# A change to a kernel

A Trainium2 kernel in raw Bass. Each change is traced through the code before it is run; then its result is given, and at the end why.

## The inputs

From the reference program:

~~~python
kernel_name = 'mk_adaln_d2_jaxref_r4_5ddfe7'
~~~

The reference program's inputs, by name, type and shape:

~~~text
L0_attn_x: float32 [16, 512, 256]
L0_attn_Wk: float32 [256, 256]
L0_attn_Wq: float32 [256, 256]
L0_attn_Wv: float32 [256, 256]
L0_attn_Wu: float32 [256, 256]
L0_attn_kln_w: float32 [16]
L0_attn_kln_b: float32 [16]
L0_attn_qln_w: float32 [16]
L0_attn_qln_b: float32 [16]
L0_ffn_w1_w: float32 [1024, 256]
L0_ffn_w1_s: float32 [1024]
L0_ffn_w2_w: float32 [1024, 256]
L0_ffn_w2_s: float32 [1024]
L0_ffn_h1_w: float32 [1024, 1024]
L0_ffn_h1_s: float32 [1024]
L0_ffn_h2_w: float32 [1024, 1024]
L0_ffn_h2_s: float32 [1024]
L0_ffn_w3_w: float32 [256, 1024]
L0_ffn_w3_s: float32 [256]
L0_c: float32 [16, 256]
L0_wmod: float32 [256, 1536]
L1_attn_W_in: float32 [256, 1024]
L1_attn_W_xproj: float32 [512, 96]
L1_attn_W_dt: float32 [64, 512]
L1_attn_b_dt: float32 [512]
L1_attn_A_log: float32 [512, 16]
L1_attn_D: float32 [512]
L1_attn_W_out: float32 [512, 256]
L1_ffn_weight: float32 [256, 256]
L1_ffn_bias: float32 [256]
L1_c: float32 [16, 256]
L1_wmod: float32 [256, 1536]
~~~

## The kernel

This version passes the check below. Parts that the changes do not touch are left out, as marked.

~~~python
from collections import namedtuple
from contextlib import ExitStack
import numpy as np
import concourse.bass as bass
from concourse import mybir
F32 = mybir.dt.float32
F32R = mybir.dt.float32r
I32 = mybir.dt.int32
ALU = mybir.AluOpType
ACT = mybir.ActivationFunctionType
AX = mybir.AxisListType
P = 128
D = 256
DC = D // P
T = 512
TT = T // P
HEADS = 16
HS = D // HEADS
HC = P // HS
HID = 1024
HM = HID // P
DI = 512
IM = DI // P
NS = 16
RANK = 64
FT = HM // 2 + 2 * HM + D // P
LN_EXP = "natural_log_exp_and_others"
BC2 = RANK + 2 * NS
QB = 32
# ... lines 30 to 36 left out
SA, CA, GA, SB, CB, GB = (DC * i for i in range(6))
Norm = namedtuple("Norm", "number outs")
Pass = namedtuple("Pass", "b att fin pre ffn nxt first before")
def build(nc, a, y_fm, x2_store=None):
    B = a["x_fm"].shape[0] - 1
    ctx = ExitStack()
    with ctx:
        def sb(name, shape, dt=F32):
            return ctx.enter_context(nc.sbuf_tensor(name, shape, dt))
        def sem(name):
            s = ctx.enter_context(nc.semaphore(name))
            sems.append(s)
            return s
        sems = []
        ident = sb("ident", [P, P])
        mean_mat = sb("mean_mat", [P, P])
# ... lines 53 to 59 left out
        win = sb("win", [P, DC, 2 * DI])
        wxp = sb("wxp", [P, IM, P])
        wdt = sb("wdt", [P, DI])
        wout = sb("wout", [P, IM, D])
        wdq = sb("wdq", [P, DC, D])
        bc_sel = sb("bc_sel", [P, 2 * NS], F32R)
# ... lines 66 to 70 left out
        ffb = sb("ffb", [P, DC])
        bdt_neg = sb("bdt_neg", [P, IM])
        a_neg = sb("a_neg", [P, IM, NS])
        d_skip = sb("d_skip", [P, IM])
        qkw = sb("qkw", [P, 8])
        eps = sb("eps", [P, 1])
        mod = [sb("mod0", [P, 6 * DC, B + 1]), sb("mod1", [P, 6 * DC, B])]
# ... lines 78 to 81 left out
        g3 = sb("g3", [P, DC])
        gbias = sb("gbias", [P, DC])
        xn = sb("xn", [P, DC, T])
        xa = sb("xa", [P, DC, T])
        xb = sb("xb", [P, DC, T])
        xc = sb("xc", [P, DC, T])
# ... lines 88 to 90 left out
        wraw = sb("wraw", [P, 2, HM * P])
# ... lines 92 to 96 left out
        ln_x = sb("ln_x", [P, DC, T])
        ln_s = sb("ln_s", [P, DC, T])
        h_ln = sb("h_ln", [P, DC, T])
# ... lines 100 to 104 left out
        b_rows = sb("b_rows", [P, 2, T])
        hb = sb("hb", [P, 8, T])
# ... lines 107 to 114 left out
        REST = 7168
        h3 = part(0, DC, T)
        dt = part(1024, IM, T)
        u = part(3072, IM, T)
        acc = part(5120, IM, T)
# ... lines 120 to 129 left out
        PAIR = 2 * D // QB
        q_y, q_p, q_t1, q_t2, = (part(REST + 16384 + 512 * i, PAIR, QB) for i in range(4))
        z_s = part(REST + 16384, IM, T)
        xd_rows = part(REST + 18432, 2, PAIR, QB)
        x_dbl = part(REST + 15360, T)
        xd_t = part(REST + 18432, DC, T)
# ... lines 136 to 140 left out
        bc_parts = sb("bc_parts", [P, T], F32R)
        ps = ctx.enter_context(nc.psum_tensor("ps", [P, 8, 512], F32))
        def bank(i):
            return ps[:, i, :]
        loaded = sem("loaded")
        set_pe, set_act, set_dve, set_pool = (sem(f"set_{e}") for e in ("pe", "act", "dve", "pool"))
        x_loaded = sem("x_loaded")
        stored = sem("stored")
        mod_ready = sem("mod_ready")
        ln_mean, ln_cent, ln_sq, ln_var, ln_log, ln_rstd, ln_norm, ln_out = (
            sem(n) for n in ("ln_mean", "ln_cent", "ln_sq", "ln_var", "ln_log", "ln_rstd", "ln_norm", "ln_out"))
        f_mean, f_cent, f_sq, f_var, f_log, f_rstd, f_norm = (
            sem(n) for n in ("f_mean", "f_cent", "f_sq", "f_var", "f_log", "f_rstd", "f_norm"))
        next_mod, next_mean_done, next_cent, next_sq, next_var_done, next_ln, next_rstd_ready, next_norm = (
            sem(n) for n in ("next_mod", "next_mean_done", "next_cent", "next_sq", "next_var_done", "next_ln", "next_rstd_ready", "next_norm"))
        qk_done, v_done, qk_squared, qk_summed, qk_logged, qk_rstd_ready, v_copied, qk_normed = (
            sem(n) for n in ("qk_done", "v_done", "qk_squared", "qk_summed", "qk_logged", "qk_rstd_ready", "v_copied", "qk_normed"))
        pads_clear, ones_set, ver_even, ver_odd = (sem(n) for n in ("pads_clear", "ones_set", "ver_even", "ver_odd"))
        s_done, max_ready, max_turned, q_shifted, st_done, exp_done, p_masked, pv_done = (
            sem(n) for n in ("s_done", "max_ready", "max_turned", "q_shifted", "st_done", "exp_done", "p_masked", "pv_done"))
        o_copied, o_summed, o_logged, o_inverted, o_normed, att_out, att_added = (
            sem(n) for n in ("o_copied", "o_summed", "o_logged", "o_inverted", "o_normed", "att_out", "att_added"))
        w_loaded = [sem(f"w_loaded{i}") for i in range(3)]
        raw_loaded = [sem(f"raw_loaded{i}") for i in range(2)]
        hi_stored = [sem(f"hi_stored{i}") for i in range(3)]
        stage_loaded = [sem(f"stage_loaded{i}") for i in range(3)]
        w_rounded, w_split, w_measured, flag_turned = (sem(n) for n in ("w_rounded", "w_split", "w_measured", "flag_turned"))
        up_done, gate_ready, gated_up, up_rounded, mid_done, gelu_done, hid_split, ffn_added = (
            sem(n) for n in ("up_done", "gate_ready", "gated_up", "up_rounded", "mid_done", "gelu_done", "hid_split", "ffn_added"))
        h_rounded, h_split, att_in = (sem(n) for n in ("h_rounded", "h_split", "att_in"))
        xp_done, xp_copied, xd_done, xd_copied, xd_split, dt_done, dt_min, dt_exp, dt_log, dt_ready, u_ready, acc_init = (
            sem(n) for n in ("xp_done", "xp_copied", "xd_done", "xd_copied", "xd_split", "dt_done", "dt_min", "dt_exp", "dt_log",
                             "dt_ready", "u_ready", "acc_init"))
        b_spread, c_spread, a_ready, b_ready, scanned, y_ready, acc_done = (
            sem(n) for n in ("b_spread", "c_spread", "a_ready", "b_ready", "scanned", "y_ready", "acc_done"))
        tail_cols, tail_b, tail_c, tail_a, tail_u, tail_scanned, tail_y, tail_acc = (
            sem(n) for n in ("tail_cols", "tail_b", "tail_c", "tail_a", "tail_u", "tail_scanned", "tail_y", "tail_acc"))
        head_b, head_c, head_a, head_u, head_scanned, head_y, head_acc = (
            sem(n) for n in ("head_b", "head_c", "head_a", "head_u", "head_scanned", "head_y", "head_acc"))
        b_by_pool, b_copied = sem("b_by_pool"), sem("b_copied")
        tail_copied, tail_by_pool, head_copied, head_by_pool = (
            sem(n) for n in ("tail_copied", "tail_by_pool", "head_copied", "head_by_pool"))
        z_done, z_copied, z_ready, gated, out_done, out_added = (
# ... lines 184 to 189 stand in the diff
            for c in range(DC):
                mm = pe.matmul(bank(bk), mean_mat[:, :], src[:, c, :], start=(c == 0), stop=(c == DC - 1))
            mm.then_inc(ln_mean, 1)
        def pe_var(pe, k, bk):
            pe.wait_ge(ln_sq, k.number)
            for c in range(DC):
                mm = pe.matmul(bank(bk), mean_mat[:, :], ln_s[:, c, :], start=(c == 0), stop=(c == DC - 1))
            mm.then_inc(ln_var, 1)
        def dve_centre(dve, src, k, bk):
            dve.wait_ge(ln_mean, k.number)
            dve.wait_ge(ln_out, k.outs)
            dve.tensor_tensor(ln_x[:, :, :], src[:, :, :], bcast_c(bank(bk)), ALU.subtract).then_inc(ln_cent, 1)
        def dve_scale(dve, k, bk):
            dve.wait_ge(ln_rstd, k.number)
            dve.tensor_tensor(ln_x[:, :, :], ln_x[:, :, :], bcast_c(bank(bk)), ALU.mult).then_inc(ln_norm, 1)
        def act_square(act, k):
            act.wait_ge(ln_cent, k.number)
            act.wait_ge(ln_norm, k.number - 1)
            act.activation(ln_s[:, :, :], ln_x[:, :, :], ACT.Square).then_inc(ln_sq, 1)
        def act_rstd(act, k, bk):
            act.wait_ge(ln_var, k.number)
            act.activation(ln_s[:, 0, :], bank(bk), ACT.Ln, bias=eps[:, 0:1]).then_inc(ln_log, 1)
            act.wait_ge(ln_log, k.number)
            act.activation(bank(bk), ln_s[:, 0, :], ACT.Exp, scale=-0.5).then_inc(ln_rstd, 1)
        def act_affine(act, dst, k, m, scale, shift):
            act.wait_ge(ln_norm, k.number)
            for c in range(DC):
                act.activation(dst[:, c, :], ln_x[:, c, :], ACT.Identity, bias=m[:, shift + c:shift + c + 1],
                               scale=m[:, scale + c:scale + c + 1]).then_inc(ln_out, 1)
        QN = 13
        Q_POOL = (3, 12)
        def quant(eng, rows, G, own, n, i):
# ... lines 222 to 224 left out
            if i == 0:
                ins = eng.tensor_reduce(q_am[:, 0:G], rows, AX.X, ALU.max, apply_absolute_value=True)
# ... lines 227 to 268 left out
        with nc.Block() as block:
            n_set = len(SETUP_LOADS) + 10
            @block.sync
            def _(sp):
# ... lines 273 to 287 left out
            def _(act):
# ... lines 289 to 300 left out
            def _(pe):
# ... lines 302 to 310 left out
                for r in range(DC):
                    rows = ffw.rearrange("p a b -> p (a b)")
# ... lines 313 to 316 left out
            def _(pool):
                pool.memset(eps[:, :], LN_EPS).then_inc(set_pool, 1)
            @block.vector
            def _(dve):
# ... lines 321 to 324 left out
                G = DC * 2 * D // HS
# ... lines 326 to 360 left out
        TAIL, HEAD, POOL_B = 4, 2, 1
        SPREAD, FA, FB = 5, 7, 6
        BACK_N = 2 * P
# ... lines 364 to 406 left out
                def _(pe):
                    pe.wait_ge(w_measured, FT + 1)
                    pe.transpose(bank(0)[0:1, 0:P], rest_col[:, :], ident[:, :]).then_inc(flag_turned, 1)
# ... lines 410 to 486 left out
        def pair_of(v, h):
            return v[:, 2 * h:2 * h + 2, :]
# ... lines 489 to 543 left out
            def tail_add(j, h):
                if fin:
                    pool.wait_ge(tail_y, since(tail_y, IM * j + 2 * h + 2))
                    if j >= 1:
                        pool.wait_ge(tail_acc, since(tail_acc, IM * (j - 1) + 2 * h + 2))
                    pool.tensor_tensor(pair_of(acc, h), pair_of(acc, h), pair_of(hb, h), ALU.add).then_inc(tail_acc, 2)
# ... lines 550 to 921 left out
            def x_proj():
                if pre:
                    pe.wait_ge(xp_copied, since(xp_copied, IM))
                    for m in range(IM):
                        mm = pe.matmul(bank(FB), wxp[:, m, :], xp[:, m, :], start=(m == 0), stop=(m == IM - 1))
                    mm.then_inc(xd_done, 1)
# ... lines 928 to 1272 left out
            def copy_b(n):
                if pre:
                    act.wait_ge(b_spread, since(b_spread, n - HEAD + 1))
                    act.wait_ge(head_by_pool, since(head_by_pool, 2 * min(HEAD, n - HEAD + 1)))
                    act.wait_ge(b_by_pool, since(b_by_pool, POOL_B * max(0, n - HEAD - 1)))
                    act.activation(b_rows[:, n % 2, :], bank(0), ACT.Copy).then_inc(b_copied, 1)
# ... lines 1279 to 1357 left out
            def square(i):
                if att:
                    act.wait_ge(qk_done, since(qk_done, i + 1))
                    if i >= 2:
                        act.wait_ge(qk_summed, since(qk_summed, i - 1))
                    act.activation(qk_sq[:, i % 2, :], bank(QK_BANK[i]), ACT.Square, scale=1.0 / float(np.sqrt(HS))).then_inc(qk_squared, 1)
# ... lines 1364 to 1397 left out
            def gate_silu(m):
                if pre:
                    act.wait_ge(z_done, since(z_done, m + 1))
                    if fin:
                        act.wait_ge(quantised, since(quantised, 2 * QN))
                    act.activation(z_s[:, m, :], bank(2 + m % 2), ACT.Silu).then_inc(z_ready, 1)
# ... lines 1404 to 1423 left out
            def copy_bc():
                if pre:
                    act.wait_ge(xd_done, since(xd_done, 1))
                    if fin:
                        act.wait_ge(tail_c, since(tail_c, TAIL))
                    act.activation(bc_parts[:, :], bank(FB), ACT.Copy).then_inc(xd_copied, 1)
            def dt_bias(m):
                if pre:
                    act.wait_ge(dt_done, since(dt_done, m + 1))
                    if fin:
                        act.wait_ge(tail_a, since(tail_a, IM * TAIL))
                    act.activation(dt[:, m, :], bank((FA, FB)[m % 2]), ACT.Relu, bias=bdt_neg[:, m:m + 1], scale=-1.0).then_inc(dt_min, 1)
            def softplus():
                if pre:
                    act.wait_ge(dt_min, since(dt_min, IM))
                    act.activation(dt, dt, ACT.Exp, scale=-1.0).then_inc(dt_exp, 1)
                    act.wait_ge(dt_exp, since(dt_exp, 1))
                    act.activation(dt, dt, ACT.Ln, bias=1.0).then_inc(dt_log, 1)
# ... lines 1442 to 1459 left out
            def skip(m):
                if pre:
                    if fin:
                        act.wait_ge(out_done, since(out_done, DC))
                    act.wait_ge(xp_copied, since(xp_copied, m + 1))
                    act.activation(acc[:, m, :], xp[:, m, :], ACT.Identity, scale=d_skip[:, m:m + 1]).then_inc(acc_init, 1)
# ... lines 1466 to 1669 left out
        def vector_pass(dve, p):
# ... lines 1671 to 1721 left out
            def tail_out(j, h):
                if fin:
                    dve.wait_ge(tail_c, since(tail_c, j + 1))
                    dve.wait_ge(tail_scanned, since(tail_scanned, IM * j + 2 * h + 2))
                    dve.tensor_tensor(pair_of(hb, h), pair_of(hb, h), spread(), ALU.mult).then_inc(tail_y, 2)
# ... lines 1727 to 1857 left out
            def split_bc():
                if pre:
                    dve.wait_ge(xd_copied, since(xd_copied, 2))
                    dve.tensor_tensor(bc_parts[BC2:P, :], bank(FB)[BC2:P, :], bc_parts[BC2:P, :].bitcast(F32), ALU.subtract).then_inc(xd_split, 1)
            def clip_dt():
                if pre:
                    dve.wait_ge(dt_log, since(dt_log, 1))
                    dve.tensor_scalar(dt, dt, 0.001, 0.1, ALU.max, ALU.min).then_inc(dt_ready, 1)
            def out_add(m):
                if fin:
                    dve.wait_ge(out_done, since(out_done, m + 1))
                    dve.wait_ge(rotated, since(rotated, 0))
                    dve.scalar_tensor_tensor(xc[:, m, :], bank((FA, FB)[m]), m2[:, GA + m:GA + m + 1], xc[:, m, :], ALU.mult,
                                             ALU.add).then_inc(out_added, 1)
# ... lines 1872 to 1883 left out
            def ff_add(m):
                if fin:
                    dve.wait_ge(ff_done, since(ff_done, m + 1))
                    dve.scalar_tensor_tensor(xc[:, m, :], bank((FA, FB)[m]), m2[:, GB + m:GB + m + 1], xc[:, m, :], ALU.mult,
                                             ALU.add).then_inc(ff_added, 1)
# ... lines 1889 to 2039 left out
            times_c(10, 0)
            next_centre()
            times_c(10, 1)
            times_b(11, 0)
            scan(11, 0)
            next_scale()
            times_b(11, 1)
            times_c(11, 0)
            ffn_add(0)
            ffn_add(1)
            scan(11, 1)
            times_c(11, 1)
        def run(passes):
            with nc.Block() as block:
                @block.sync
                def _(sp):
                    for p in passes:
                        sync_pass(sp, p)
                    for p in passes:
                        finish(sp, p)
                @block.gpsimd
                def _(pool):
                    for p in passes:
                        gpsimd_pass(pool, p)
                @block.tensor
                def _(pe):
                    for p in passes:
                        tensor_pass(pe, p)
                @block.scalar
                def _(act):
                    for p in passes:
                        scalar_pass(act, p)
                @block.vector
                def _(dve):
                    for p in passes:
                        vector_pass(dve, p)
        def turn_over():
            with nc.Block() as block:
# ... lines 2078 to 2083 stand in the diff
                pool.memset(xb[:, :, :], 0.0).then_inc(set_pool, 1)
                pool.wait_ge(set_pool, 2)
        with nc.Block() as block:
            @block.gpsimd
            def _(pool):
                pool.memset(mod[0][:, :, B:B + 1], 0.0).then_inc(set_pool, 1)
                pool.wait_ge(set_pool, 3)
            @block.scalar
            def _(act):
                act.preload_act_table_set(LN_EXP)
        has_rest = None
        run([Pass(-1, False, False, False, False, True, False, ())])
        turn_over()
        run([Pass(0, True, False, False, False, False, True, ())])
        has_rest = find_flag()
        feed = Pass(0, False, False, False, True, True, False, ())
        whole_0 = Pass(0, True, False, False, True, True, False, ())
        run([feed, Pass(1, True, False, True, True, True, False, (whole_0,))])
        turn_over()
        with nc.Fori(0, (B - 2) // 7) as turn:
            steady = []
            for i in range(7):
# ... lines 2106 to 2113 stand in the diff
    return np.ascontiguousarray(v.reshape(-1, P).T)
def kernel(**inputs):
    import concourse.bacc as _bacc
    from concourse.bass_utils import run_bass_kernel_spmd as _run
    g = {k: np.asarray(v) for k, v in inputs.items()}
    x = g["L0_attn_x"]
    B = x.shape[0]
    f = np.float32
    a = {}
    x_fm = x.reshape(B, T, DC, P).transpose(0, 3, 2, 1)
    a["x_fm"] = np.concatenate([x_fm, np.zeros((1,) + x_fm.shape[1:], f)])
    a["wqk"] = rows_in(np.concatenate([g["L0_attn_Wq"].T, g["L0_attn_Wk"].T], axis=1), DC)
    a["wv"] = rows_in(g["L0_attn_Wv"].T, DC)
    wu = np.zeros((2, 2, 4, 32, D), f)
    wu[:, :, :, :HS] = g["L0_attn_Wu"].T.reshape(2, 4, 2, HS, D).transpose(0, 2, 1, 3, 4)
    a["wu"] = rows_in(wu.reshape(4 * P, D), 4)
    up = np.stack([g[f"L0_ffn_w{i}_w"].reshape(HM, P, DC, P).transpose(0, 3, 2, 1) for i in (1, 2)], axis=2)
    a["wffn"] = np.concatenate(
        [up.reshape(HM // 2, 2, P, HM * P // 2).transpose(0, 2, 1, 3).reshape(HM // 2, P, HM * P)]
# ... lines 2133 to 2139 left out
    a["win"] = rows_in(g["L1_attn_W_in"], DC)
    wxp = g["L1_attn_W_xproj"]
    a["wxp"] = rows_in(np.concatenate([wxp, wxp[:, RANK:]], axis=1), IM)
    a["wdt"] = np.concatenate([g["L1_attn_W_dt"], np.zeros((P - RANK, DI), f)])
    a["wout"] = rows_in(g["L1_attn_W_out"], IM)
    a["bdt"] = columns(g["L1_attn_b_dt"])
    a["a_log"] = rows_in(g["L1_attn_A_log"], IM).reshape(P, -1)
    a["d_skip"] = columns(g["L1_attn_D"])
    a["ffw"] = rows_in(g["L1_ffn_weight"], DC).reshape(P, -1)
    a["ffb"] = columns(g["L1_ffn_bias"])
    part, col = np.arange(P)[:, None], np.arange(P)[None, :]
# ... lines 2151 to 2168 left out
~~~

## The check

Each version is built for the chip and then run in the instruction-level simulator with its race detector on. The run must end, and the outputs must be finite and agree with the reference within bounds. A version can fail by a data race, a semaphore race, a deadlock, NaN or inf, wrong values, a read of memory that it has not written, or a refusal by the build. The simulator fills memory that was never written with NaN and refuses most reads of bytes that still belong to an earlier tile. The race detector takes semaphore waits and drains, with what follows from them, as order. Queue order serves between TensorE's matmuls and transposes, except in the row-tile case below; on another engine it does not order a compute instruction's write after an earlier compute instruction's read, whatever the distance. It also counts as data races, when nothing orders them, two engines on one PSUM bank and 32-partition quadrant, reads included; two matmuls from different row tiles of one tiling mode into one bank and quadrant; and two Pool instructions in which different Q7 cores both read or both write the same 16 partitions, the cores being counted from each operand's start partition. A wait on an engine's compute instruction covers its earlier compute instructions. Most reads of SBUF or PSUM bytes last written under another tensor's name are refused, padding included.

## Change 1, to the kernel above

~~~diff
--- before.py
+++ after.py
@@ -184,6 +184,13 @@
             sem(n) for n in ("z_done", "z_copied", "z_ready", "gated", "out_done", "out_added"))
         tok_done, tok_copied, quantised, back_done, back_copied, ff_done, ff_added, out_ready, rotated = (
             sem(n) for n in ("tok_done", "tok_copied", "quantised", "back_done", "back_copied", "ff_done", "ff_added", "out_ready", "rotated"))
+        skip_ready, y_summed, y_pool_summed, c_copied, c_by_pool, end_bias = (
+            sem(n) for n in ("skip_ready", "y_summed", "y_pool_summed", "c_copied", "c_by_pool", "end_bias"))
+        end_mean, end_cent, end_sq, end_var = [ln_mean, f_mean, next_mean_done], [ln_cent, f_cent, next_cent], [ln_sq, f_sq, next_sq], [ln_var, f_var, next_var_done]
+        end_log, end_rstd, end_norm = [ln_log, f_log, next_ln], [ln_rstd, f_rstd, next_rstd_ready], [ln_norm, f_norm, next_norm]
+        end_out, end_added, end_ready = [ln_out, h_rounded, h_split], [out_added, att_added], [out_ready, rotated]
+        end_out_done, end_ff, end_ff_added = [out_done, att_out], [ff_done, mid_done], [ff_added, ffn_added]
+        end_tok, end_quant, end_back, end_cols = ([first, sem(first.name + "_last")] for first in (tok_done, quantised, back_done, back_copied))
         def bcast_c(v, n=DC):
             return v[:, None, :].to_broadcast([P, n, T])
         def pe_mean(pe, src, k, bk):
@@ -2078,6 +2085,564 @@
                 @block.gpsimd
                 def _(pool):
                     pool.sem_clear(range(sems[0].num, sems[-1].num + 1))
+        def closing():
+            LAST = B - 1
+            SETS = 4
+            x_in = part(REST + 0, IM, T)
+            step = part(REST + 2048, IM, T)
+            drive = part(REST + 4096, IM, T)
+            state = part(REST + 6144, SETS * IM, T)
+            z_last = part(REST + 14336, IM, T)
+            rows_bc = bc_parts[:, :]
+            skips = [xd_t[:, 0, :], xd_t[:, 1, :], h_ln[:, 0, :], h_ln[:, 1, :]]
+            raw = wraw.rearrange("p a b -> p (a b)")
+            b_kept = [raw[:, i * T:(i + 1) * T] for i in range(3)]
+            c_kept = [raw[:, 3 * T:4 * T], xa[:, 0, :]]
+            low = xa[:, 1, :]
+            sets = [(hb[:, 0:4, :], hb[:, 4:8, :]), (state[:, 0:4, :], state[:, 4:8, :])]
+            Ln = namedtuple("Ln", "src dst x sq mean_at var_at at scale shift")
+            lns = [Ln(xb, h3, ln_x, ln_s, 0, 1, LAST, CA, SA),
+                   Ln(xc, h_ln, ln_x, ln_s, 4, 4, LAST - 1, CB, SB),
+                   Ln(xb, drive[:, 2:4, :], xn, drive[:, 0:2, :], 6, 7, LAST, CB, SB)]
+            Out = namedtuple("Out", "x ln rows cols banks gates bias at")
+            outs = [Out(xc, 1, xd_rows.rearrange("p a b c -> p a (b c)"), x_in[:, 0:2, :], (4, 4), acc, gbias, LAST - 1),
+                    Out(xb, 2, step[:, 0:2, :], step[:, 2:4, :], (6, 7), z_last, g3, LAST)]
+            def col(at, i):
+                return mod[1][:, i, at:at + 1]
+            def tile(n, m):
+                return state[:, (n % SETS) * IM + m, :]
+            def decay_bank(m):
+                return bank(7 - m % 2)
+            with nc.Block() as block:
+                @block.gpsimd
+                def _(pool):
+                    def tail_times(j):
+                        pool.wait_ge(tail_copied, j + 1)
+                        if j >= 2:
+                            pool.wait_ge(tail_acc, 2 * (j - 1))
+                        row = b_rows[:, j % 2, None, :].to_broadcast([P, 2, T])
+                        pool.tensor_tensor(pair_of(sets[j % 2][0], 1), pair_of(u, 1), row, ALU.mult).then_inc(tail_by_pool, 1)
+                    def tail_add(j, h):
+                        pool.wait_ge(tail_y, 2 * j + h + 1)
+                        if j >= 1:
+                            pool.wait_ge(tail_acc, 2 * (j - 1) + h + 1)
+                        pool.tensor_tensor(pair_of(acc, h), pair_of(acc, h), pair_of(sets[j % 2][0], h), ALU.add).then_inc(tail_acc, 1)
+                    def times_b(n, m):
+                        pool.wait_ge(b_copied, n + 1)
+                        if n == 0:
+                            pool.wait_ge(u_ready, m // 2 + 1)
+                            pool.wait_ge(tail_acc, 2 * TAIL)
+                        if n >= SETS:
+                            if m < IM - 1:
+                                pool.wait_ge(y_summed, 3 * (n - SETS) + m + 1)
+                            else:
+                                pool.wait_ge(y_pool_summed, n - SETS + 1)
+                        pool.tensor_tensor(tile(n, m), drive[:, m, :], b_kept[n % 3], ALU.mult).then_inc(b_by_pool, 1)
+                    def times_c(n):
+                        pool.wait_ge(c_copied, n + 1)
+                        pool.wait_ge(scanned, IM * (n + 1))
+                        pool.tensor_tensor(tile(n, 3), tile(n, 3), c_kept[n % 2], ALU.mult).then_inc(c_by_pool, 1)
+                    for decays in (sets[0][1], sets[1][1]):
+                        pool.memset(decays.rearrange("p (a b) t -> p a b t", b=2)[:, :, 1, 0:1], 0.0).then_inc(tail_cols, 1)
+                    tail_times(0)
+                    tail_times(1)
+                    for j in range(TAIL):
+                        tail_add(j, 0)
+                        tail_add(j, 1)
+                        if j + 2 < TAIL:
+                            tail_times(j + 2)
+                    for n in range(2):
+                        for m in range(IM):
+                            times_b(n, m)
+                    for n in range(NS - 1):
+                        if n + 2 < NS:
+                            times_b(n + 2, 0)
+                            times_b(n + 2, 1)
+                        times_c(n)
+                        if n + 2 < NS:
+                            times_b(n + 2, 2)
+                            times_b(n + 2, 3)
+                @block.tensor
+                def _(pe):
+                    def mean(i):
+                        k = lns[i]
+                        if i:
+                            pe.wait_ge(end_added[i - 1], DC)
+                        for c in range(DC):
+                            mm = pe.matmul(bank(k.mean_at), mean_mat[:, :], k.src[:, c, :], start=(c == 0), stop=(c == DC - 1))
+                        mm.then_inc(end_mean[i], 1)
+                    def var(i):
+                        k = lns[i]
+                        pe.wait_ge(end_sq[i], 1)
+                        for c in range(DC):
+                            mm = pe.matmul(bank(k.var_at), mean_mat[:, :], k.sq[:, c, :], start=(c == 0), stop=(c == DC - 1))
+                        mm.then_inc(end_var[i], 1)
+                    def tail_row(which, j):
+                        if which == 0 and j >= 1:
+                            pe.wait_ge(tail_u, j)
+                            pe.wait_ge(tail_copied, j)
+                        if which == 1 and j >= 1:
+                            pe.wait_ge(tail_y, 2 * j)
+                        row = which * NS + NS - TAIL + j
+                        pe.matmul(bank(5 + which), bc_sel[:, row:row + 1].to_broadcast([P, P]), bc_parts[:, :], start=True,
+                                  stop=True).then_inc((tail_b, tail_c)[which], 1)
+                    def in_proj(m):
+                        pe.wait_ge(end_out[0], DC)
+                        for c in range(DC):
+                            mm = pe.matmul(bank(m), win[:, c, m * P:(m + 1) * P], h3[:, c, :], start=(c == 0), stop=(c == DC - 1))
+                        mm.then_inc(xp_done, 1)
+                    def x_proj():
+                        for m in range(IM):
+                            pe.wait_ge(xp_copied, m + 1)
+                            mm = pe.matmul(bank(4), wxp[:, m, :], x_in[:, m, :], start=(m == 0), stop=(m == IM - 1))
+                        mm.then_inc(xd_done, 1)
+                    def dt_proj(m):
+                        pe.wait_ge(xd_copied, 1)
+                        pe.wait_ge(skip_ready, m + 1)
+                        pe.matmul(bank(m), wdt[:, m * P:(m + 1) * P], low, start=True, stop=True).then_inc(dt_done, 1)
+                    def gate_in(m):
+                        pe.wait_ge(dt_min, m + 1)
+                        for c in range(DC):
+                            mm = pe.matmul(bank(m), win[:, c, DI + m * P:DI + (m + 1) * P], h3[:, c, :], start=(c == 0),
+                                           stop=(c == DC - 1))
+                        mm.then_inc(z_done, 1)
+                    def row_b(n):
+                        pe.wait_ge(xd_split, 1)
+                        if n >= 1:
+                            pe.wait_ge(b_copied, n)
+                        pe.matmul(bank(4), bc_sel[:, n:n + 1].to_broadcast([P, P]), rows_bc, start=True, stop=True).then_inc(b_spread, 1)
+                    def row_c(n):
+                        if n == 0:
+                            pe.wait_ge(tail_u, TAIL)
+                            pe.wait_ge(tail_copied, TAIL)
+                        else:
+                            pe.wait_ge(y_ready, 3 * n)
+                            pe.wait_ge(c_copied, n)
+                        pe.matmul(bank(5), bc_sel[:, NS + n:NS + n + 1].to_broadcast([P, P]), rows_bc, start=True, stop=True).then_inc(c_spread, 1)
+                    def add(n, m):
+                        if n == 0:
+                            pe.wait_ge(z_ready, m + 1)
+                        if m < IM - 1 or n == NS - 1:
+                            pe.wait_ge(y_ready, 3 * n + m + 1)
+                        else:
+                            pe.wait_ge(c_by_pool, n + 1)
+                        mm = pe.matmul(bank(m), ident[:, :], tile(n, m), start=(n == 0), stop=(n == NS - 1))
+                        mm.then_inc(y_summed if m < IM - 1 else y_pool_summed, 1)
+                    def add_skip(m):
+                        pe.wait_ge(skip_ready, m + 1)
+                        pe.matmul(bank(m), ident[:, :], skips[m], start=False, stop=False)
+                    def out_proj_one(m):
+                        k = outs[0]
+                        if m == 0:
+                            pe.wait_ge(gated, 2)
+                            pe.wait_ge(b_copied, NS)
+                        else:
+                            pe.wait_ge(end_added[0], 1)
+                        for i in range(IM):
+                            mm = pe.matmul(bank(k.banks[m]), wout[:, i, m * P:(m + 1) * P], k.gates[:, i, :], start=(i == 0), stop=(i == IM - 1))
+                        mm.then_inc(end_out_done[0], 1)
+                    def out_proj_last():
+                        k = outs[1]
+                        for i in range(IM):
+                            pe.wait_ge(gated, 2 + i + 1)
+                            for m in range(DC):
+                                mm = pe.matmul(bank(k.banks[m]), wout[:, i, m * P:(m + 1) * P], k.gates[:, i, :], start=(i == 0), stop=(i == IM - 1))
+                                if i == IM - 1:
+                                    mm.then_inc(end_out_done[1], 1)
+                    def turn(i, pair):
+                        k = outs[i]
+                        pe.wait_ge(end_out[i + 1], DC)
+                        if i == 0 and pair == 1:
+                            pe.wait_ge(end_quant[0], 4)
+                        for t in range(2):
+                            at = (2 * pair + t) * P
+                            for c in range(DC):
+                                mm = pe.transpose(bank(k.banks[pair])[:, t * D + c * P:t * D + (c + 1) * P], lns[k.ln].dst[:, c, at:at + P], ident[:, :])
+                        mm.then_inc(end_tok[i], 1)
+                    def back(i, pair):
+                        k = outs[i]
+                        pe.wait_ge(end_quant[i], QN * (pair + 1))
+                        if i == 0:
+                            pe.wait_ge(end_quant[i], QN + 4)
+                            if pair:
+                                pe.wait_ge(end_cols[i], 1)
+                        for c in range(DC):
+                            for t in range(2):
+                                mm = pe.transpose(bank(k.banks[pair])[:, c * BACK_N + t * P:c * BACK_N + (t + 1) * P],
+                                                  k.rows[:, pair, t * D + c * P:t * D + (c + 1) * P], ident[:, :])
+                        mm.then_inc(end_back[i], 1)
+                    def ff(i, m):
+                        k = outs[i]
+                        pe.wait_ge(end_cols[i], 2)
+                        if i == 0 and m:
+                            pe.wait_ge(end_ff_added[0], 1)
+                        for c in range(DC):
+                            mm = pe.matmul(bank(k.banks[m]), wdq[:, c, m * P:(m + 1) * P], k.cols[:, c, :], start=(c == 0), stop=(c == DC - 1))
+                        mm.then_inc(end_ff[i], 1)
+                    tail_row(0, 0)
+                    mean(0)
+                    tail_row(1, 0)
+                    tail_row(0, 1)
+                    var(0)
+                    tail_row(1, 1)
+                    in_proj(0)
+                    tail_row(0, 2)
+                    in_proj(1)
+                    in_proj(2)
+                    tail_row(1, 2)
+                    in_proj(3)
+                    tail_row(0, 3)
+                    x_proj()
+                    tail_row(1, 3)
+                    for m in range(IM):
+                        dt_proj(m)
+                    row_b(0)
+                    gate_in(0)
+                    row_b(1)
+                    gate_in(1)
+                    row_c(0)
+                    gate_in(2)
+                    row_b(2)
+                    gate_in(3)
+                    for n in range(NS):
+                        add(n, 0)
+                        if 1 <= n:
+                            add(n - 1, 3)
+                        if 1 <= n < 3:
+                            add_skip(2 * n - 2)
+                            add_skip(2 * n - 1)
+                        add(n, 1)
+                        if n + 1 < NS:
+                            row_c(n + 1)
+                        if n + 3 < NS:
+                            row_b(n + 3)
+                        add(n, 2)
+                        if n == NS - 3:
+                            out_proj_one(0)
+                        if n == NS - 2:
+                            out_proj_one(1)
+                            mean(1)
+                    add(NS - 1, 3)
+                    var(1)
+                    out_proj_last()
+                    turn(0, 0)
+                    mean(2)
+                    turn(0, 1)
+                    var(2)
+                    back(0, 0)
+                    turn(1, 0)
+                    turn(1, 1)
+                    back(0, 1)
+                    ff(0, 0)
+                    ff(0, 1)
+                    back(1, 0)
+                    back(1, 1)
+                    ff(1, 0)
+                    ff(1, 1)
+                @block.scalar
+                def _(act):
+                    def square(i):
+                        act.wait_ge(end_cent[i], 1)
+                        act.activation(lns[i].sq[:, :, :], lns[i].x[:, :, :], ACT.Square).then_inc(end_sq[i], 1)
+                    def rstd(i):
+                        k = lns[i]
+                        act.wait_ge(end_var[i], 1)
+                        act.activation(k.sq[:, 0, :], bank(k.var_at), ACT.Ln, bias=eps[:, 0:1]).then_inc(end_log[i], 1)
+                        act.wait_ge(end_log[i], 1)
+                        act.activation(bank(k.var_at), k.sq[:, 0, :], ACT.Exp, scale=-0.5).then_inc(end_rstd[i], 1)
+                    def affine(i):
+                        k = lns[i]
+                        act.wait_ge(end_norm[i], 1)
+                        for c in range(DC):
+                            act.activation(k.dst[:, c, :], k.x[:, c, :], ACT.Identity, bias=col(k.at, k.shift + c),
+                                           scale=col(k.at, k.scale + c)).then_inc(end_out[i], 1)
+                    def tail_decay(j, h):
+                        if j >= 2:
+                            act.wait_ge(tail_scanned, 2 * (j - 2) + h + 1)
+                        n = NS - TAIL + j
+                        for m in (2 * h, 2 * h + 1):
+                            act.activation(sets[j % 2][1][:, m, m % 2:T], dt[:, m, m % 2:T], ACT.Identity, bias=1.0,
+                                           scale=a_neg[:, m, n:n + 1]).then_inc(tail_a, 1)
+                    def copy_tail(j):
+                        act.wait_ge(tail_b, j + 1)
+                        if j >= 2:
+                            act.wait_ge(tail_by_pool, j - 1)
+                        act.activation(b_rows[:, j % 2, :], bank(5), ACT.Copy).then_inc(tail_copied, 1)
+                    def copy_x(m):
+                        act.wait_ge(xp_done, m + 1)
+                        act.activation(x_in[:, m, :], bank(m), ACT.Copy).then_inc(xp_copied, 1)
+                    def skip(m):
+                        act.activation(skips[m], bank(m), ACT.Identity, scale=d_skip[:, m:m + 1]).then_inc(skip_ready, 1)
+                    def copy_low():
+                        act.wait_ge(xd_done, 1)
+                        act.activation(low, bank(4), ACT.Copy).then_inc(xd_copied, 1)
+                    def copy_bc():
+                        act.wait_ge(tail_c, TAIL)
+                        act.activation(rows_bc, bank(4), ACT.Copy).then_inc(xd_copied, 1)
+                    def dt_bias(m):
+                        act.wait_ge(dt_done, m + 1)
+                        act.activation(step[:, m, :], bank(m), ACT.Relu, bias=bdt_neg[:, m:m + 1], scale=-1.0).then_inc(dt_min, 1)
+                    def softplus(h):
+                        act.wait_ge(dt_min, 2 * h + 2)
+                        act.activation(pair_of(step, h), pair_of(step, h), ACT.Exp, scale=-1.0).then_inc(dt_exp, 1)
+                        act.wait_ge(dt_exp, h + 1)
+                        act.activation(pair_of(step, h), pair_of(step, h), ACT.Ln, bias=1.0).then_inc(dt_log, 1)
+                    def gate_silu(m):
+                        act.wait_ge(z_done, m + 1)
+                        act.activation(z_last[:, m, :], bank(m), ACT.Silu).then_inc(z_ready, 1)
+                    def copy_b(n):
+                        act.wait_ge(b_spread, n + 1)
+                        if n >= 3:
+                            act.wait_ge(b_by_pool, IM * (n - 2))
+                        act.activation(b_kept[n % 3], bank(4), ACT.Copy).then_inc(b_copied, 1)
+                    def copy_c(n):
+                        act.wait_ge(c_spread, n + 1)
+                        if n >= 2:
+                            act.wait_ge(c_by_pool, n - 1)
+                        act.activation(c_kept[n % 2], bank(5), ACT.Copy).then_inc(c_copied, 1)
+                    def decay(n, m):
+                        s = IM * n + m
+                        if s >= 2:
+                            act.wait_ge(scanned, s - 1)
+                        else:
+                            act.wait_ge(tail_y, 2 * TAIL)
+                        if n == 0:
+                            act.wait_ge(dt_ready, m // 2 + 1)
+                        act.activation(decay_bank(m), step[:, m, :], ACT.Identity, bias=1.0, scale=a_neg[:, m, n:n + 1]).then_inc(a_ready, 1)
+                    def cols(i, pair):
+                        k = outs[i]
+                        act.wait_ge(end_back[i], 1 + pair)
+                        act.activation(k.cols[:, :, pair * BACK_N:(pair + 1) * BACK_N], bank(k.banks[pair]).rearrange("p (c t) -> p c t", c=DC),
+                                       ACT.Copy).then_inc(end_cols[i], 1)
+                    def bias(i, m):
+                        k = outs[i]
+                        act.wait_ge(end_ff_added[i], m + 1)
+                        act.wait_ge(end_bias, 2)
+                        act.activation(k.x[:, m, :], k.x[:, m, :], ACT.Identity, bias=k.bias[:, m:m + 1]).then_inc(end_ready[i], 1)
+                    def store(i):
+                        act.wait_ge(end_ready[i], DC)
+                        act.dma_start(y_fm[outs[i].at], outs[i].x[:, :, :]).then_inc(stored, 16)
+                    act.wait_ge(tail_cols, 2)
+                    tail_decay(0, 0)
+                    copy_tail(0)
+                    tail_decay(0, 1)
+                    copy_tail(1)
+                    tail_decay(1, 0)
+                    square(0)
+                    tail_decay(1, 1)
+                    rstd(0)
+                    tail_decay(2, 0)
+                    affine(0)
+                    tail_decay(2, 1)
+                    copy_tail(2)
+                    copy_x(0)
+                    skip(0)
+                    copy_x(1)
+                    skip(1)
+                    tail_decay(3, 0)
+                    copy_x(2)
+                    copy_x(3)
+                    skip(2)
+                    skip(3)
+                    copy_tail(3)
+                    copy_low()
+                    copy_bc()
+                    tail_decay(3, 1)
+                    for m in range(IM):
+                        dt_bias(m)
+                    softplus(0)
+                    copy_b(0)
+                    softplus(1)
+                    copy_b(1)
+                    decay(0, 0)
+                    decay(0, 1)
+                    copy_c(0)
+                    gate_silu(0)
+                    for n in range(NS):
+                        if n + 2 < NS:
+                            copy_b(n + 2)
+                        decay(n, 2)
+                        if n == 0:
+                            gate_silu(1)
+                            gate_silu(2)
+                        decay(n, 3)
+                        if n == 0:
+                            gate_silu(3)
+                            act.preload_act_table_set(LN_EXP)
+                        if n + 1 < NS:
+                            decay(n + 1, 0)
+                            decay(n + 1, 1)
+                        if n + 1 < NS - 1:
+                            copy_c(n + 1)
+                    square(1)
+                    rstd(1)
+                    affine(1)
+                    square(2)
+                    rstd(2)
+                    affine(2)
+                    cols(0, 0)
+                    cols(0, 1)
+                    bias(0, 0)
+                    bias(0, 1)
+                    store(0)
+                    cols(1, 0)
+                    cols(1, 1)
+                    bias(1, 0)
+                    bias(1, 1)
+                    store(1)
+                @block.vector
+                def _(dve):
+                    def centre(i):
+                        k = lns[i]
+                        dve.wait_ge(end_mean[i], 1)
+                        if i == 1:
+                            dve.wait_ge(end_out[0], DC)
+                        dve.tensor_tensor(k.x[:, :, :], k.src[:, :, :], bcast_c(bank(k.mean_at)), ALU.subtract).then_inc(end_cent[i], 1)
+                    def scale(i):
+                        k = lns[i]
+                        dve.wait_ge(end_rstd[i], 1)
+                        dve.tensor_tensor(k.x[:, :, :], k.x[:, :, :], bcast_c(bank(k.var_at)), ALU.mult).then_inc(end_norm[i], 1)
+                    def two(i):
+                        return bank(i)[:, None, :].to_broadcast([P, 2, T])
+                    def tail_in(j):
+                        dve.wait_ge(tail_b, j + 1)
+                        if j >= 2:
+                            dve.wait_ge(tail_acc, 2 * (j - 2) + 1)
+                        dve.tensor_tensor(pair_of(sets[j % 2][0], 0), pair_of(u, 0), two(5), ALU.mult).then_inc(tail_u, 1)
+                    def tail_scan(j, h):
+                        if j == 0:
+                            dve.wait_ge(tail_cols, 2)
+                        dve.wait_ge(tail_a, IM * j + 2 * h + 2)
+                        dve.wait_ge((tail_u, tail_by_pool)[h], j + 1)
+                        both = pair_of(sets[j % 2][0], h).rearrange("p a t -> p (a t)")
+                        dve.tensor_tensor_scan(both, pair_of(sets[j % 2][1], h).rearrange("p a t -> p (a t)"), both, 0.0, ALU.mult,
+                                               ALU.add).then_inc(tail_scanned, 1)
+                    def tail_out(j, h):
+                        v = pair_of(sets[j % 2][0], h)
+                        dve.wait_ge(tail_c, j + 1)
+                        dve.wait_ge(tail_scanned, 2 * j + h + 1)
+                        dve.tensor_tensor(v, v, two(6), ALU.mult).then_inc(tail_y, 1)
+                    def split_bc():
+                        dve.wait_ge(xd_copied, 2)
+                        dve.tensor_tensor(rows_bc[BC2:P, :], bank(4)[BC2:P, :], rows_bc[BC2:P, :].bitcast(F32), ALU.subtract).then_inc(xd_split, 1)
+                    def clip_dt(h):
+                        dve.wait_ge(dt_log, h + 1)
+                        dve.tensor_scalar(pair_of(step, h), pair_of(step, h), 0.001, 0.1, ALU.max, ALU.min).then_inc(dt_ready, 1)
+                    def make_u(h):
+                        dve.wait_ge(dt_ready, h + 1)
+                        dve.wait_ge(xp_copied, 2 * h + 2)
+                        dve.tensor_tensor(pair_of(drive, h), pair_of(step, h), pair_of(x_in, h), ALU.mult).then_inc(u_ready, 1)
+                    def scan(n, m):
+                        s = IM * n + m
+                        dve.wait_ge(a_ready, s + 1)
+                        dve.wait_ge(b_by_pool, s + 1)
+                        dve.tensor_tensor_scan(tile(n, m), decay_bank(m), tile(n, m), 0.0, ALU.mult, ALU.add).then_inc(scanned, 1)
+                    def times_c(n, m):
+                        dve.wait_ge(c_spread, n + 1)
+                        dve.wait_ge(scanned, IM * n + m + 1)
+                        dve.tensor_tensor(tile(n, m), tile(n, m), bank(5), ALU.mult).then_inc(y_ready, 1)
+                    def gate_one(h):
+                        dve.wait_ge(tail_acc, 2 * (TAIL - 1) + h + 1)
+                        dve.tensor_tensor(pair_of(acc, h), pair_of(acc, h), pair_of(z_s, h), ALU.mult).then_inc(gated, 1)
+                    def gate_last(m):
+                        if m < IM - 1:
+                            dve.wait_ge(y_summed, 3 * (NS - 1) + m + 1)
+                        else:
+                            dve.wait_ge(y_pool_summed, NS)
+                        dve.tensor_tensor(z_last[:, m, :], bank(m), z_last[:, m, :], ALU.mult).then_inc(gated, 1)
+                    def find_bias(i):
+                        k = outs[i]
+                        dve.tensor_tensor(k.bias[:, :], mod[1][:, GB:GB + DC, k.at:k.at + 1].rearrange("p a b -> p (a b)"), ffb[:, :],
+                                          ALU.mult).then_inc(end_bias, 1)
+                    def out_add(i, m):
+                        k = outs[i]
+                        dve.wait_ge(end_out_done[i], m + 1)
+                        dve.scalar_tensor_tensor(k.x[:, m, :], bank(k.banks[m]), col(k.at, GA + m), k.x[:, m, :], ALU.mult,
+                                                 ALU.add).then_inc(end_added[i], 1)
+                    def ff_add(i, m):
+                        k = outs[i]
+                        dve.wait_ge(end_ff[i], m + 1)
+                        dve.scalar_tensor_tensor(k.x[:, m, :], bank(k.banks[m]), col(k.at, GB + m), k.x[:, m, :], ALU.mult,
+                                                 ALU.add).then_inc(end_ff_added[i], 1)
+                    def quantise(i, pair, *steps):
+                        k = outs[i]
+                        rows = k.rows[:, pair, :].rearrange("p (a b) -> p a b", b=QB)
+                        found = bank(k.banks[pair]).rearrange("p (a b) -> p a b", b=QB)
+                        for s in steps:
+                            if s == 0:
+                                dve.wait_ge(end_tok[i], pair + 1)
+                                if i:
+                                    dve.wait_ge(end_quant[0], 2 * QN)
+                            quant(dve, rows if s == QN - 1 else found, PAIR, end_quant[i], QN * pair, s)
+                    tail_in(0)
+                    tail_scan(0, 0)
+                    centre(0)
+                    tail_scan(0, 1)
+                    tail_out(0, 0)
+                    tail_out(0, 1)
+                    tail_in(1)
+                    tail_scan(1, 0)
+                    scale(0)
+                    tail_scan(1, 1)
+                    tail_out(1, 0)
+                    tail_out(1, 1)
+                    tail_in(2)
+                    tail_scan(2, 0)
+                    tail_scan(2, 1)
+                    tail_out(2, 0)
+                    tail_out(2, 1)
+                    tail_in(3)
+                    find_bias(0)
+                    find_bias(1)
+                    tail_scan(3, 0)
+                    split_bc()
+                    tail_scan(3, 1)
+                    tail_out(3, 0)
+                    tail_out(3, 1)
+                    clip_dt(0)
+                    make_u(0)
+                    clip_dt(1)
+                    make_u(1)
+                    for n in range(NS):
+                        scan(n, 0)
+                        if n == 1:
+                            gate_one(0)
+                        if n == 2:
+                            gate_one(1)
+                        if n == NS - 2:
+                            out_add(0, 0)
+                        scan(n, 1)
+                        times_c(n, 0)
+                        if n == NS - 1:
+                            out_add(0, 1)
+                        scan(n, 2)
+                        times_c(n, 1)
+                        scan(n, 3)
+                        if n == NS - 1:
+                            centre(1)
+                        times_c(n, 2)
+                    times_c(NS - 1, 3)
+                    for m in range(IM):
+                        gate_last(m)
+                    scale(1)
+                    quantise(0, 0, *range(6))
+                    out_add(1, 0)
+                    out_add(1, 1)
+                    quantise(0, 0, *range(6, 9))
+                    centre(2)
+                    quantise(0, 0, *range(9, QN))
+                    quantise(0, 1, *range(6))
+                    scale(2)
+                    quantise(0, 1, *range(6, QN))
+                    quantise(1, 0, *range(QN))
+                    quantise(1, 1, *range(QN))
+                    ff_add(0, 0)
+                    ff_add(0, 1)
+                    ff_add(1, 0)
+                    ff_add(1, 1)
+                @block.sync
+                def _(sp):
+                    sp.wait_ge(stored, 32)
         with nc.Block() as block:
             @block.gpsimd
             def _(pool):
@@ -2106,8 +2671,7 @@
                 steady.append(Pass(turn * 7 + (2 + i), True, True, True, True, True, False, tuple(steady)))
             run(steady)
             turn_over()
-        last = Pass(B, False, True, True, False, False, False, ())
-        run([last, Pass(B + 1, False, True, False, False, False, False, (last,))])
+        closing()
 def rows_in(w, chunks):
     return np.ascontiguousarray(w.reshape(chunks, P, -1).transpose(1, 0, 2))
 def columns(v):
~~~

### Trace

1. Hunks in order.
   - Hunk 1 adds semaphores (`skip_ready`, `y_summed`, `y_pool_summed`, `c_copied`, `c_by_pool`, `end_bias` and the `_last` ones) and lists that reuse old semaphores under `end_*` names.
   - Hunk 2 adds `closing()`, one block on all five engines. It carves `x_in`, `step`, `drive`, `state`, `z_last` out of `part`, reuses `wraw`, `xa`, `hb`, `h_ln`, `xd_t`, `bc_parts`, and uses PSUM banks 0 to 7.
   - Hunk 3 replaces the last `run([...])` with `closing()`, after a `turn_over()` that clears the semaphores.

2. Do semaphores start at zero, and do the new ones fall inside the clear? `turn_over` clears `range(sems[0].num, sems[-1].num + 1)`, and `sem()` appends each new one, so the new names are inside. The closing waits are absolute, and the last `turn_over()` precedes them. Closed, as far as the printed lines show.

3. Does the opening dispatch run without a cycle? PE issues `tail_row(0,0)` with no wait, raising `tail_b` to 1, then `mean(0)` on bank 0, then `tail_row(1,0)` on bank 6. Pool's two memsets raise `tail_cols` to 2, so ACT passes `wait_ge(tail_cols, 2)`. `copy_tail(0)` raises `tail_copied` to 1, and `tail_times(0)` raises `tail_by_pool` to 1. DVE's `tail_in(0)` raises `tail_u` to 1. PE's `tail_row(0,1)` waits for `tail_u` 1 and `tail_copied` 1, both reachable. `tail_row(1,1)` waits for `tail_y` 2, which needs `tail_scan(0,1)` (`tail_a` 4, `tail_by_pool` 1) and `tail_c` 1. `in_proj(0)` waits for `end_out[0]` 2, through `scale(0)`, behind `tail_scan(1,0)`, which needs `tail_u` 2 and `tail_a` 6; ACT issues those decays before `rstd(0)`. No cycle here.

4. Banks 0 to 3. `var(0)` rewrites bank 0 after `end_sq`, which follows DVE's read through `end_cent`. `in_proj(0)` waits for `end_out[0]`, beyond `scale(0)`. `dt_proj(m)` waits for `skip_ready` m+1, and ACT issues `copy_x(m)` before `skip(m)`. `gate_in(m)` waits for `dt_min` m+1, and `add(0,m)` for `z_ready` m+1. The accumulation opens with `start=(n == 0)`, and `add_skip` runs at n=1 and 2 with `start=False`. At n=1, `add(0,3)` comes before `add_skip(0)` and `add_skip(1)`; skips 2 and 3 come at n=2. Each bank's group is open by then. Sound.

5. Banks 6 and 7. `decay_bank(m)` gives 7, 6, 7, 6. For s=0 and s=1 ACT waits for `tail_y` 8, so DVE has finished bank 6. For s=2 it waits for `scanned` 1, the scan that used bank 7; for a middle s=30, `scanned` 29; for s=63, `scanned` 62. Each time the previous user of that bank is finished. Sound.

6. Bank 4 until the rows. `x_proj` writes, ACT's `copy_low` and `copy_bc` read, and DVE's `split_bc` reads after `xd_copied` 2. `row_b(0)` waits for `xd_split` 1. Later, `row_b(n)` waits for `b_copied` n, and only ACT reads the row. One engine at a time.

7. Bank 5 in the tail has two readers. PE writes the row and increments `tail_b`. ACT reads it in `copy_tail`:
   `act.wait_ge(tail_b, j + 1)` then `act.activation(b_rows[:, j % 2, :], bank(5), ACT.Copy)`.
   DVE reads it in `tail_in`:
   `dve.wait_ge(tail_b, j + 1)` then `dve.tensor_tensor(..., pair_of(u, 0), two(5), ALU.mult)`, where `two(5)` is `bank(5)` broadcast.
   Both cover 128 partitions of bank 5. Does anything order the two reads?
   - j=0, DVE side: `tail_in(0)` is the first DVE instruction, and its only wait is `tail_b` 1. `tail_copied` is not waited for.
   - j=0, ACT side: before `copy_tail(0)` stand `wait_ge(tail_cols, 2)` and `tail_decay(0,0)`, which has no wait for j below 2. `copy_tail(0)` itself waits for `tail_b` 1. `tail_u` is not waited for, and Pool's `tail_cols` memsets wait for nothing from DVE.
   So both reads follow the same PE matmul and neither follows the other.

8. Does an indirect chain order the later ones? For j=2, `copy_tail(2)` waits for `tail_by_pool` 1, and ACT has passed `tail_scanned` 2 and `end_norm` 1; DVE's `scale(0)` behind `end_norm` precedes `tail_in(2)`. No chain runs from `tail_in(2)` to `copy_tail(2)`. In the other direction, `tail_in(2)` waits for `tail_acc` 1, which does not depend on `copy_tail(2)`. PE's `tail_row(0, j)` waits on both `tail_u` and `tail_copied`, which protects the rewrite but does not separate the readers.

9. Is read against read a fault? The check counts two engines on one bank and quadrant, reads included. The PSUM page of the Trainium skill agrees: a ScalarE read with a VectorE read on one bank and quadrant raises `PSUM_COLLISION`, and colliding readers mostly get wrong data. The suspicion stands, and it is met at j=0.

10. Bank 5 in the main loop. `row_c(n)` raises `c_spread`; ACT's `copy_c(n)` and DVE's `times_c(n, m)` both wait for `c_spread` n+1. For n=1, ACT issues `decay(1,0)`, `decay(1,1)`, then `copy_c(1)`. DVE issues `scan(1,0)`, `scan(1,1)`, then `times_c(1,0)`, which needs only `scanned` 5. `scan(1,1)` needs `a_ready` 6, given by `decay(1,1)`, ahead of `copy_c(1)`. Nothing makes `times_c(1,0)` follow `copy_c(1)`. By contrast, `times_c(1,1)` follows `scan(1,2)`, whose `decay(1,2)` sits after `copy_c(1)`, so that one is ordered. The same unordered pair recurs for `times_c(n,0)` up to n=14; n=15 has no `copy_c`.

11. The rest, briefly. `tile(n, m)` is reused after `y_summed` 3(n-4)+m+1 (n=4, m=0 needs 1; n=15, m=2 needs 36), which matches three increments per n. `copy_b(n)` waits for `b_by_pool` 4(n-2): n=3 needs 4, n=15 needs 52. `out_proj_one(0)` at n=13 needs `b_copied` 16; `row_b(15)` was issued at n=12. `sp.wait_ge(stored, 32)` matches two stores. The bodies of `quant` and `part` are left out, so they carry no verdict.

12. Weighing: no deadlock appears in the places traced. The unordered ACT and DVE reads of bank 5 exist from the first tail row on any schedule, since no wait links them, and again in `copy_c` against `times_c`. The forecast is a data race, as a PSUM bank conflict, met first at `tail_in(0)` against `copy_tail(0)`.

Verdict before the run: it fails with a data race (chance of passing: 8 in 100).

### Result

The version failed with a data race.

~~~text
PsumBankConflict: PSUM bank conflict (core 0): Activation READ(ps) and the earlier DVE READ(ps) both use PSUM bank 5, partitions 0-31, and nothing orders them: the earlier instruction is DVE instruction #3454 and engine Activation is only synchronized with DVE instructions through #3453.
Prior Instruction I-27999 : DVE TensorTensor wait:S[tail_b]>=1 out=[dt.float32@hb_set:[[4096, 128], [1, 1024]]] in=[dt.float32@kept_set+3072:[[7168, 128], [1, 1024]], dt.float32@ps_set+2560:[[4096, 128], [0, 2], [1, 512]]] op=AluOpType.mult  update:S[tail_u]++1
Current Instruction I-27657 : ACT Activation wait:S[tail_b]>=1 out=[dt.float32@b_rows_set:[[1024, 128], [1, 512]]] in=[dt.float32@ps_set+2560:[[4096, 128], [1, 512]], 0, 1, 0] func=ActivationFunctionType.Copy  update:S[tail_copied]++1
~~~

## Trying a fix

Steps 7 and 10 found it: DVE #3454, `tail_in(0)`, and Activation's `copy_tail(0)` each wait only for `tail_b` 1 on bank 5. ACT must wait for `tail_u`. For `copy_c`, DVE must wait: ACT's later decays feed `times_c(n, 1)`, so the reverse would deadlock.

~~~diff
--- before.py
+++ after.py
@@ -2366,4 +2366,5 @@
                     def copy_tail(j):
                         act.wait_ge(tail_b, j + 1)
+                        act.wait_ge(tail_u, j + 1)
                         if j >= 2:
                             act.wait_ge(tail_by_pool, j - 1)
@@ -2540,4 +2541,6 @@
                     def times_c(n, m):
                         dve.wait_ge(c_spread, n + 1)
+                        if n < NS - 1:
+                            dve.wait_ge(c_copied, n + 1)
                         dve.wait_ge(scanned, IM * n + m + 1)
                         dve.tensor_tensor(tile(n, m), tile(n, m), bank(5), ALU.mult).then_inc(y_ready, 1)
~~~

Every bank 5 row now has its two readers in a fixed order. The risk is a cycle. `tail_in(1)` needs `tail_a` 4, issued before `copy_tail(1)`; `copy_c(n)` needs `y_ready` 3n and `c_by_pool` n-1, both from earlier rounds; n=15 has no copy and no new wait. The left-out body of `quant` and a fault behind the first read remain as risks. Chance of passing: 80 in 100.

The patched version passed the check.

The pass confirms that both added orders fit without a cycle; the patched version was not run on a chip. It cures the fault and gives up the overlap of the bank 5 reads. The hunks were not tested apart, so `times_c` is not proven alone. "DVE must wait" and "the reverse would deadlock" go too far: `copy_c(n)` waiting for `y_ready` 3n+1, given by `times_c(n, 0)`, makes no cycle. "ACT must wait for `tail_u`" goes too far as well: by the printed code, `tail_in(j)` waiting for `tail_copied` j+1 makes no cycle either.

## Why change 1 failed

The deciding rule is the check's: two engines on one PSUM bank and 32-partition quadrant conflict, reads included, unless something orders them. A common producer orders each reader after the write, but not one reader against the other.

Nothing protected these lines before, because `closing()` is new.

A run on a chip would be harmed if the reads overlap: the PSUM page of the Trainium skill says ScalarE and VectorE reads of one bank and quadrant raise `PSUM_COLLISION` and mostly return wrong data (not run).

The trace in hindsight. Steps 7 and 9 decided it. One side remark is false. Step 4 says "`var(0)` rewrites bank 0", but `lns[0]` has `mean_at` 0 and `var_at` 1, so `var(0)` writes bank 1; `in_proj(1)` still waits there for `end_out[0]`, so nothing else changes. Step 11's `y_summed` formula holds only for m below 3; `times_b(n, 3)` waits for `y_pool_summed` n-3. Recounted and right: `tail_y` 8, `scanned` 1, 29 and 62, `y_summed` 1 and 36, `b_by_pool` 4 and 52. Step 10's unordered pair, which exists at n=0 as well, is ordered in the patched version, though no message named it. `quant` and `part` rested on left-out lines.

To carry over. When a second engine reads a PSUM bank and 32-partition quadrant, check that one reader is ordered after the other, by a wait on its completion or through a chain of waits, and not just after the producing matmul, since unordered accesses by two engines there conflict, reads included.
